# A change to a kernel

A Trainium2 kernel in raw Bass. Each change is traced through the code before it is run; then its result is given, and at the end why.

## The inputs

From the reference program:

~~~python
kernel_name = 'mk_gnn_resnorm_d2_gnn_r64_e0b596'
~~~

The reference program's inputs, by name, type and shape:

~~~text
x: float32 [100000, 32]
src: int32 [25000]
dst: int32 [25000]
edge_attr_16: float32 [25000, 16]
L0_gnn_drone_feat: float32 [64, 16]
L0_gnn_node_W: float32 [64, 32]
L0_gnn_node_b: float32 [64]
L0_gnn_drone_W: float32 [64, 16]
L0_gnn_drone_b: float32 [64]
L0_gnn_convW0: float32 [256, 64]
L0_gnn_att_src0: float32 [4, 64]
L0_gnn_att_dst0: float32 [4, 64]
L0_gnn_convb0: float32 [64]
L0_gnn_ln_g0: float32 [64]
L0_gnn_ln_b0: float32 [64]
L0_gnn_convW1: float32 [256, 64]
L0_gnn_att_src1: float32 [4, 64]
L0_gnn_att_dst1: float32 [4, 64]
L0_gnn_convb1: float32 [64]
L0_gnn_ln_g1: float32 [64]
L0_gnn_ln_b1: float32 [64]
L0_gnn_out_W: float32 [32, 64]
L0_gnn_out_b: float32 [32]
L1_gnn_W_bond: float32 [16, 1024]
L1_gnn_b_bond: float32 [1024]
L1_gnn_W_ih: float32 [96, 32]
L1_gnn_W_hh: float32 [96, 32]
L1_gnn_b_ih: float32 [96]
L1_gnn_b_hh: float32 [96]
~~~

## The kernel

This version passes the check below. Parts that the changes do not touch are left out, as marked.

~~~python
import numpy as np
import concourse.bass as bass
from concourse import mybir
from contextlib import ExitStack
F32 = mybir.dt.float32
I32 = mybir.dt.int32
ALU = mybir.AluOpType
ACT = mybir.ActivationFunctionType
AX = mybir.AxisListType
P = 128
N_NODES, N_EDGES = 100000, 25000
XF, HF, HEADS, BONDF, STEPS = 32, 64, 4, 16, 4
T = -(-N_EDGES // P)
EP = P * T
DB = -(-N_NODES // (16 * P))
NP = DB * 16 * P
NROWS = NP + EP
BT = 28
# ... lines 19 to 29 left out
K_ID, K_C64, K_C32, K_LT = (i * P for i in range(4))
K_J2, K_J4 = 4 * P, 4 * P + 2
# ... lines 32 to 37 left out
W_IH = W_XW[1] + 512
W_HH = W_IH + 3 * P
W_COL = W_HH + 3 * P
(C_NODEB, C_DRONEB, C_OUTB, C_BIHR, C_BIHZ, C_BIHN, C_BHHR, C_BHHZ, C_BHHN) = range(9)
C_CONVB, C_G, C_B = [9, 12], [10, 13], [11, 14]
# ... lines 43 to 55 left out
D_BC = [D_C0 + 1, D_C0 + 2]
D_OBC, D_EPS, D_BR, D_BZ, D_NBZ = D_C0 + 3, D_C0 + 4, D_C0 + 5, D_C0 + 6, D_C0 + 7
D_END = D_C0 + 8
def build(nc, x, src, dst, attr, consts, weights, prep, bondw, sel, out):
    ctx = ExitStack()
    with ctx:
# ... lines 62 to 83 left out
        r2 = sb("r2", T * HF)
        r3 = sb("r3", 2 * QB * 512)
        stage = sb("stage", 2 * BT * HF)
        l12 = sb("l12", 12 * T)
# ... lines 88 to 90 left out
        ps = ctx.enter_context(nc.psum_tensor("ps", [P, 8, 512], F32))
        def k(c, n=P):
            return kc[:, c:c + n]
        ident = k(K_ID)
        def col(c):
            return wt[:, W_COL + c:W_COL + c + 1]
        def dcol(c):
            return dv[:, c:c + 1]
# ... lines 99 to 102 left out
        ns_f, nl_f, pm, sm, last, ns_neg, nl_neg, pm_neg, sm_neg = (carve(T) for _ in range(9))
# ... lines 104 to 113 left out
        def barrier(eng, who, clear=()):
# ... lines 115 to 123 left out
        def phase_sems(phase, names):
            return [nc.alloc_semaphore(name=f"{phase}_{n}") for n in names.split()]
# ... lines 126 to 314 left out
        def lay(region, n):
            off[0] += n
            return region[:, off[0] - n:off[0]]
        xr, xt_b = [lay(r2, 512) for _ in range(2)], [lay(r2, 512) for _ in range(2)]
        hb, h1b, zc, sq, tn = ([lay(r2, 1024) for _ in range(2)] for _ in range(5))
# ... lines 320 to 325 left out
        x1_blk = x1_tab[0:NP, :].rearrange("(b p n) f -> b p (n f)", p=P, n=16)
        out_blk = out[0:NP, :].rearrange("(b p n) f -> b p (n f)", p=P, n=16)
        def blk(ap, b):
            return ap[bass.ds(b, 1)].rearrange("o p f -> (o p) f")
        def pairs(eng, first, n, body):
            if n - first > 1:
                with eng.Fori(first // 2, n // 2) as i:
                    body(2 * i, i, 2)
            if n % 2:
                body(n - 1, n // 2, 1)
# ... lines 336 to 339 left out
        def dense_sp(sp, first, n):
            def load(b, s):
                sp.dma_start(xr[s], blk(x_blk, b)).then_inc(dn[s], 16)
            def store(b, s):
                sp.wait_ge(dn_t1e, b + s + 3)
                sp.dma_start(blk(h1_blk, b + s), h1o[s]).then_inc(dn_st, 16)
                sp.wait_ge(dn_xe, b + s + 3)
                sp.dma_start(blk(x1_blk, b + s), x1o[s]).then_inc(dn_st, 16)
                sp.wait_ge(dn_st, 32 * b + 32 * s + 32)
                sp.sem_inc(dn_free, 1)
# ... lines 350 to 479 left out
        def dense_dve(dve, first, n, between=None):
# ... lines 481 to 564 left out
        def carry_dve(dve, ends, kk, row, op0, op1, first, reverse=False):
# ... lines 566 to 606 left out
        def gat_logits(l):
# ... lines 608 to 612 left out
            def sp_(sp):
                def load(b, slot):
                    if l == 0:
                        sp.dma_start(stg[slot].rearrange("p (d c) -> p d c", d=2),
                                     r1[:].rearrange("p (d c) -> p d c", d=2)[:, :, bass.ds(b * SB, SB)])\
                            .then_inc(s_in[slot], 16)
                    else:
                        sp.dma_start(stg[slot], r2[:, bass.ds(b * (BT * HF), BT * HF)])\
                            .then_inc(s_in[slot], 16)
                        sp.dma_start(ht[slot][:, :, :, 1, :],
                                     blk(h1d_dram, b).rearrange("p (q h c) -> p q h c", q=QB, h=2)
                                     ).then_inc(s_inh[slot], 16)
                def body(b, half, slot, ahead=True):
                    if ahead:
                        sp.wait_ge(s_l12, b + 1)
                        sp.sem_inc(s_off, 1)
                        sp.wait_ge((x_in, h1_in)[l], b + 2)
                        load(b + 1, 1 - slot)
                    sp.wait_ge(s_ht, QB * b + QB + ahead_ht)
                    sp.dma_start(blk(ht_dram[l], b), ht_flat[slot]).then_inc(s_st, 16)
                    if l == 0:
                        sp.dma_start(blk(xt_dram, b), xtb[slot]).then_inc(s_st, 16)
                    sp.wait_ge(s_st, (32 - 16 * l) * b + (32 - 16 * l))
                    sp.sem_inc(s_free, 1)
# ... lines 637 to 701 left out
        def softmax_dve(dve, l):
# ... lines 703 to 714 left out
            e, sf, mf, mr, t0, t1, tot = nar
# ... lines 716 to 743 left out
            dve.sem_inc(sx_act, 1)
# ... lines 745 to 767 left out
        def softmax_act(act, l):
            e, sf, mf, mr, t0, t1, tot = nar
# ... lines 770 to 782 left out
        def gat_values(l):
            sems = phase_sems(f"v{l}", "in0 in1 mm pr fd y")
# ... lines 785 to 788 left out
            def sp_(sp):
                def load(b, slot):
                    sp.dma_start(ht_flat[slot], blk(ht_dram[l], b)).then_inc(s_in[slot], 16)
                def body(b, half, slot):
                    sp.wait_ge(s_y, PB * b + 1)
                    load(b + 1, 1 - slot)
# ... lines 795 to 800 left out
                def body(b, half, slot):
                    pe.wait_ge(s_in[slot], 16 * half + 16)
                    for j in range(PB):
                        pe.wait_ge(s_pr, PB * b + j + 1)
                        for d in range(2):
                            m = mm(ps[:, 2 * (j % 2) + d, :], ht[slot][:, j // 2, j % 2, d, :],
                                   wt[:, W_XW[l]:W_XW[l] + 512], start=True, stop=True)
                        m.then_inc(s_mm, 1)
                loop(pe, EB, body)
            def dve_(dve):
                v = nc.vector
                def finish(b, j):
# ... lines 813 to 816 left out
                    v.tensor_reduce(y64[:, :, bass.ds(b * BT + 2 * j, 2)].rearrange("p f t -> p t f"),
                                    fold[g].rearrange("p (t h f) -> p t f h", t=2, h=HEADS),
                                    AX.X, ALU.add).then_inc(s_y, 1)
# ... lines 820 to 832 left out
                dve.sem_inc(s_pr, 2)
# ... lines 834 to 837 left out
        def tile_flags(dve, flag):
            nc.vector.tensor_copy(steps.rearrange("p (i t) -> p i t", t=T),
                                  flag.unsqueeze(1).broadcast_to([P, 16, T])).then_inc(sc, 1)
# ... lines 841 to 854 left out
        def gat_post(l):
            sems = phase_sems(f"p{l}", "in0 in1 sel tmp row tr st z zc sq v sd rs rt re r tn rl hn to oe free dma")
# ... lines 857 to 867 left out
            def sp_(sp):
                def load(b, slot):
                    if l == 0:
                        sp.dma_start(res[slot].rearrange("p (q h c) -> p q h c", q=QB, h=2),
                                     blk(ht_dram[0], b).rearrange("p (q h d c) -> p q h d c", q=QB, h=2, d=2)
                                     [:, :, :, 1, :]).then_inc(s_in[slot], 16)
                    else:
                        sp.dma_start(res[slot], blk(h1d_dram, b)).then_inc(s_in[slot], 16)
                        sp.dma_start(xin[slot].rearrange("p (q c) -> p q c", q=QB),
                                     blk(xt_dram, b).rearrange("p (q d c) -> p q d c", q=QB, d=2)
                                     [:, :, 1, :]).then_inc(s_in[slot], 16)
                def body(b, half, slot, ahead=True):
                    if ahead:
                        sp.wait_ge(s_oe, NU * b + 2)
                        load(b + 1, 1 - slot)
                    if l == 0:
                        sp.wait_ge(s_hn, NU * b + NU)
                        sp.dma_start(blk(h1d_dram, b), hout[slot]).then_inc(s_dma, 16)
                        sp.wait_ge(s_dma, 16 * b + 16)
                        sp.sem_inc(s_free, 1)
                if l == 0:
                    sp.sem_inc(s_free, 2)
                for part, c in zip(psel, (0, 1024)):
                    sp.dma_start(part, sel[0:8, c:c + part.shape[1]]).then_inc(s_sel, 16)
# ... lines 892 to 896 left out
            def pe_(pe):
                mm, tr = nc.tensor.matmul, nc.tensor.transpose
                def body(b, half, slot):
                    pe.wait_ge(s_row, b + 1)
                    for i, couple in couples:
                        w = NU * b + i
                        def stats(kk):
                            for g, q0, nq in couple:
                                pe.wait_ge(s_sq, per * w + 2 * kk + g + 1)
                                for j in range((2 - kk) * nq):
                                    c = 2 + 2 * kk
                                    m = mm(ps[:, 4 + g, c * j:c * (j + 1)], psq[g][:, j * P:(j + 1) * P],
                                           k((K_J2, K_J4)[kk], c), start=True, stop=True)
                                m.then_inc(s_v, 1)
                            for g, q0, nq in couple:
                                pe.wait_ge(s_rs, per * w + 2 * kk + g + 1)
                                tr(ps[0:4 * nq, 4 + g, P:2 * P], prs[g][:, 0:4 * nq], ident).then_inc(s_rt, 1)
# ... lines 914 to 920 left out
                        for g, q0, nq in couple:
                            pe.wait_ge(s_oe, w + g + 1)
                            for j in range(2 * nq):
                                c = (2 * q0 + j) * P
                                t = tr(ps[:, g, j * P:(j + 1) * P], stg[slot][:, c:c + P], ident)
# ... lines 926 to 931 left out
                        for g, q0, nq in couple:
                            pe.wait_ge(s_hn, w + g + 1)
                            ho = hout[slot][:, q0 * 256:(q0 + nq) * 256]
                            if l == 0:
                                for j in range(2 * nq):
                                    t = tr(ps[:, 6 + g, j * P:(j + 1) * P], ho[:, j * P:(j + 1) * P], ident)
                                t.then_inc(s_to, 1)
                            else:
# ... lines 940 to 942 left out
                                mm(ps[:, 6 + g, 0:m], k(K_C32), xin[slot][:, q0 * P:q0 * P + m],
# ... lines 944 to 948 left out
                        if l == 1:
                            stats(1)
                            for g, q0, nq in couple:
                                pe.wait_ge(s_tn, 2 * w + 2 + g + 1)
                                for j in range(nq):
                                    t = tr(ps[:, g, j * P:(j + 1) * P], ptn[g][:, j * P:(j + 1) * P], ident)
# ... lines 955 to 957 left out
            def act_(act):
                a = nc.scalar.activation
                def body(b, half, slot):
                    for i, couple in couples:
                        w = NU * b + i
                        def stats(kk):
                            for g, q0, nq in couple:
                                act.wait_ge(s_v, per * w + 2 * kk + g + 1)
                                a(prs[g][:, 0:4 * nq], ps[:, 4 + g, 0:4 * nq], ACT.Sqrt,
                                  bias=dcol(D_EPS)).then_inc(s_sd, 1)
                            for g, q0, nq in couple:
                                act.wait_ge(s_rt, per * w + 2 * kk + g + 1)
                                a(prt[g][0:4 * nq, :], ps[0:4 * nq, 4 + g, P:2 * P],
                                  ACT.Identity).then_inc(s_re, 1)
                        for g, q0, nq in couple:
                            act.wait_ge(s_tr, w + g + 1)
                            a(pst[g][:, 0:nq * 256], ps[:, g, 0:nq * 256], ACT.Identity).then_inc(s_st, 1)
                        for g, q0, nq in couple:
                            act.wait_ge(s_z, per * w + g + 1)
                            a(psq[g][:, 0:nq * 256], ps[:, 2 + g, 0:nq * 256], ACT.Square,
                              bias=dcol(D_BC[l])).then_inc(s_sq, 1)
                            a(pzc[g][:, 0:nq * 256], ps[:, 2 + g, 0:nq * 256], ACT.Identity,
                              bias=dcol(D_BC[l])).then_inc(s_zc, 1)
                        stats(0)
                        for g, q0, nq in couple:
                            act.wait_ge(s_tn, per * w + g + 1)
                            a(ptn[g][:, 0:nq * 256], ptn[g][:, 0:nq * 256], ACT.Relu, bias=col(C_B[l]),
                              scale=col(C_G[l])).then_inc(s_rl, 1)
                        if l == 1:
                            for g, q0, nq in couple:
                                m = nq * P
                                act.wait_ge(s_z, 2 * w + 2 + g + 1)
                                a(psq[g][:, 0:m], ps[:, 6 + g, 0:m], ACT.Square,
                                  bias=dcol(D_OBC)).then_inc(s_sq, 1)
                                a(pzc[g][:, 0:m], ps[:, 6 + g, 0:m], ACT.Identity,
                                  bias=dcol(D_OBC)).then_inc(s_zc, 1)
                            stats(1)
                loop(act, EB, body)
            def dve_(dve):
                v = nc.vector
                def sums(b, slot):
                    v.tensor_tensor(ptmp.rearrange("p (t f) -> p t f", f=HF),
                                    pm[:, bass.ds(b * BT, BT)].unsqueeze(2).broadcast_to([P, BT, HF]),
                                    carry[:, 0:HF].unsqueeze(1).broadcast_to([P, BT, HF]),
# ... lines 1002 to 1006 left out
                def body(b, half, slot):
# ... lines 1008 to 1011 left out
                    for i, couple in couples:
                        w = NU * b + i
                        def norm(kk):
                            for g, q0, nq in couple:
                                dve.wait_ge(s_sd, per * w + 2 * kk + g + 1)
                                v.reciprocal(prs[g][:, 0:4 * nq], prs[g][:, 0:4 * nq]).then_inc(s_rs, 1)
                            for g, q0, nq in couple:
                                n = nq * (256, P)[kk]
                                dve.wait_ge(s_r, per * w + 2 * kk + g + 1)
                                dve.wait_ge(s_zc, per * w + 2 * kk + g + 1)
                                v.tensor_tensor(ptn[g][:, 0:n], pzc[g][:, 0:n], ps[:, 4 + g, 0:n],
                                                ALU.mult).then_inc(s_tn, 1)
                        norm(0)
                        for g, q0, nq in couple:
                            dve.wait_ge(s_rl, w + g + 1)
                            v.tensor_tensor(hout[slot][:, q0 * 256:(q0 + nq) * 256],
                                            res[slot][:, q0 * 256:(q0 + nq) * 256],
                                            ptn[g][:, 0:nq * 256], ALU.add).then_inc(s_hn, 1)
                        if l == 1:
                            norm(1)
                        for g, q0, nq in couple:
                            dve.wait_ge(s_to, w + g + 1)
                            if l == 0:
                                v.tensor_copy(r2[:, bass.ds(b * (BT * HF) + q0 * 256, nq * 256)],
                                              ps[:, 6 + g, 0:nq * 256]).then_inc(s_oe, 1)
                            else:
                                v.tensor_copy(r2[:, bass.ds(b * (BT * XF) + q0 * P, nq * P)],
                                              ps[:, g, 0:nq * P]).then_inc(s_oe, 1)
                    dve.wait_ge(s_oe, NU * b + NU + 2)
                    dve.sem_inc(rows_ready, 1)
                dve.sem_inc(s_oe, 2)
# ... lines 1043 to 1198 stand in the diff
        hd = r3[:, 0:T * XF]
        y32 = r1[:, 0:T * XF].rearrange("p (f t) -> p f t", t=T)
        ag = r1[:, T * XF:2 * T * XF]
        uw = l12[:, 0:4 * 512]
        vb = l12[:, 2048:2048 + P]
        mi = [sem(f"mi_in{s}") for s in range(2)]
        mi_tr, mi_cp, ld_bond, ld_uw = sem("mi_tr"), sem("mi_cp"), sem("ld_bond"), sem("ld_uw")
        def init_sp(sp):
            def load(b, slot):
                sp.dma_start(stg[slot].rearrange("p (d c) -> p d c", d=2),
                             r1[:].rearrange("p (d c) -> p d c", d=2)[:, :, bass.ds(b * SB, SB)])\
                    .then_inc(mi[slot], 16)
            sp.dma_start(bondv, sort_s[1:EP + 1, 2:PAY].rearrange("(p t) c -> p t c", t=T)).then_inc(ld_bond, 16)
            sp.dma_start(l12[:, 0:2176], bondw).then_inc(ld_uw, 16)
            sp.wait_ge(got_x1, 2 * ALL)
            load(0, 0)
            with sp.Fori(0, EB // 2) as i:
                for s in range(2):
                    sp.wait_ge(mi_cp, 4 * i + 2 * s + 1)
                    load(2 * i + s + 1, 1 - s)
        def init_pe(pe):
            tr = nc.tensor.transpose
            def body(b, half, slot):
                pe.wait_ge(mi[slot], 16 * half + 16)
                pe.wait_ge(mi_cp, 2 * b + 1)
                for d in range(2):
                    for q in range(QB):
                        t = tr(ps[:, 2 * d + q // 4, (q % 4) * P:(q % 4 + 1) * P],
                               stg[slot][:, d * SB + q * P:d * SB + (q + 1) * P], ident)
                t.then_inc(mi_tr, 1)
            loop(pe, EB, body)
        def init_act(act):
            a = nc.scalar.activation
            def body(b, half, slot):
                act.wait_ge(mi_tr, b + 1)
                for o, d in ((hs, 0), (hd, 1)):
                    for p, (c, n) in enumerate(PARTS):
                        last_ = a(o[:, bass.ds(b * SB + c, n)], ps[:, 2 * d + p, 0:n], ACT.Identity)
                last_.then_inc(mi_cp, 2)
            act.sem_inc(mi_cp, 1)
            loop(act, EB, body)
        mg = [sem(f"mg_in{s}") for s in range(2)]
        mg_mm, mg_v, mg_pr, mg_rd, mg_y = (sem(f"mg_{n}") for n in ("mm", "v", "pr", "rd", "y"))
        hq = [stage[:, s * SB:(s + 1) * SB] for s in range(2)]
# ... lines 1243 to 1246 left out
        def msg_sp(sp):
            def load(b, slot):
                sp.dma_start(hq[slot], hd[:, bass.ds(b * SB, SB)]).then_inc(mg[slot], 16)
            load(0, 0)
            with sp.Fori(0, EB // 2) as i:
                for s in range(2):
                    sp.wait_ge(mg_y, 2 * QB * i + QB * s + 1)
                    load(2 * i + s + 1, 1 - s)
# ... lines 1255 to 1264 left out
        def msg_dve_group(dve, m, b, q):
# ... lines 1266 to 1268 left out
            for r in range(2):
                dve.wait_ge(mg_mm, w + r + 1)
                v.tensor_tensor(
                    mprod[r].rearrange("p (t i k) -> p t i k", t=2, k=BONDF),
                    ps[:, 3 + 2 * r:5 + 2 * r, :].rearrange("p t (i k) -> p t i k", k=BONDF),
                    bondv[:, bass.ds(b * BT + 4 * q + 2 * r, 2), :].unsqueeze(2)
                    .broadcast_to([P, 2, XF, BONDF]), ALU.mult).then_inc(mg_pr, 1)
            for r in range(2):
                dve.wait_ge(mg_pr, w + r + 3)
                v.tensor_reduce(msum[:, r * 64:(r + 1) * 64],
                                mprod[r].rearrange("p (u k) -> p u k", k=BONDF), AX.X, ALU.add).then_inc(mg_rd, 1)
            dve.wait_ge(mg_v, u + 1)
            dve.wait_ge(mg_rd, w + 2)
            v.tensor_tensor(y32[:, :, bass.ds(b * BT + 4 * q, 4)].rearrange("p f t -> p t f"),
                            msum.rearrange("p (t f) -> p t f", f=XF),
                            ps[:, 7, 0:P].rearrange("p (t f) -> p t f", f=XF), ALU.add).then_inc(mg_y, 1)
            dve.wait_ge(mg_y, u + 2)
        def msg_pe(pe):
            def body(b, half, slot):
                pe.wait_ge(mg[slot], 16 * half + 16)
                for q in range(QB):
                    msg_pe_group(pe, 0, b, hq[slot], q)
            loop(pe, EB, body)
        def msg_dve(dve):
            def body(b, half, slot):
                for q in range(QB):
                    msg_dve_group(dve, 0, b, q)
            dve.sem_inc(mg_pr, 2)
            dve.sem_inc(mg_y, 1)
            loop(dve, EB, body)
        ering = [stage[:, s * SB:(s + 1) * SB] for s in range(2)]
        etmp = stage[:, 2 * SB:3 * SB]
# ... lines 1301 to 1303 left out
        r_tmp, r_row, r_st, r_free = (sem(f"r_{n}") for n in ("tmp", "row", "st", "free"))
        def form_rows(dve, b, slot, tmp, row, before):
            v = nc.vector
            v.tensor_tensor(etmp.rearrange("p (t f) -> p t f", f=XF),
                            pm_s[:, bass.ds(b * BT, BT)].unsqueeze(2).broadcast_to([P, BT, XF]),
                            carry[:, 0:XF].unsqueeze(1).broadcast_to([P, BT, XF]), ALU.mult).then_inc(tmp, 1)
            dve.wait_ge(tmp, before + b + 1)
            v.tensor_tensor(ering[slot].rearrange("p (t f) -> p t f", f=XF),
                            y32[:, :, bass.ds(b * BT, BT)].rearrange("p f t -> p t f"),
                            etmp.rearrange("p (t f) -> p t f", f=XF), ALU.add).then_inc(row, 1)
            dve.wait_ge(row, before + b + 1)
        def rows_dve(dve, m):
            def body(b, half, slot):
                dve.wait_ge(r_free, EB * m + b + 1)
                form_rows(dve, b, slot, r_tmp, r_row, EB * m)
            if m == 0:
                dve.sem_inc(r_free, 2)
            loop(dve, EB, body)
            dve.wait_ge(r_free, EB * (m + 1) + 2)
        def rows_sp(sp, m):
            def body(b, half, slot):
                sp.wait_ge(r_row, EB * m + b + 1)
                sp.dma_start(agg_tab[0:EP, :].rearrange("(p t) f -> p (t f)", t=T)
                             [:, bass.ds(b * SB, SB)], ering[slot]).then_inc(r_st, 16)
                sp.wait_ge(r_st, 16 * EB * m + 16 * b + 16)
                sp.sem_inc(r_free, 1)
            loop(sp, EB, body)
            sp.sem_inc(agg_stored, 1)
        es = {n: sem(f"e_{n}") for n in ("tmp", "row", "tr", "at", "mm", "rz", "u", "n", "dc", "h")}
        def srcgru_pe(pe, m):
            s = es
            mm, tr = nc.tensor.matmul, nc.tensor.transpose
            def body(b, half, slot):
# ... lines 1337 to 1344 left out
                for p, (c, n) in enumerate(PARTS):
# ... lines 1346 to 1348 left out
                    for g in range(2):
                        mm(ps[:, 4 * p + g, 0:n], gate(W_IH, g), e_at[p], start=True, stop=False)
                        mm(ps[:, 4 * p + g, 0:n], gate(W_HH, g), h, start=False, stop=True).then_inc(s["mm"], 1)
                    mm(ps[:, 4 * p + 2, 0:n], gate(W_HH, 2), h, start=True, stop=True).then_inc(s["mm"], 1)
# ... lines 1353 to 1355 left out
        def srcgru_act(act, m):
            s = es
            a = nc.scalar.activation
            def body(b, half, slot):
                for p, (c, n) in enumerate(PARTS):
                    w = 2 * EB * m + 2 * b + p
                    act.wait_ge(s["tr"], w + 1)
                    a(e_at[p], ps[:, 4 * p + 3, 0:n], ACT.Identity).then_inc(s["at"], 1)
                for p, (c, n) in enumerate(PARTS):
                    w = 2 * EB * m + 2 * b + p
                    act.wait_ge(s["mm"], 4 * w + 1)
                    a(e_r[p], ps[:, 4 * p, 0:n], ACT.Sigmoid, bias=dcol(D_BR)).then_inc(s["rz"], 1)
                    act.wait_ge(s["mm"], 4 * w + 2)
                    a(e_z[p], ps[:, 4 * p + 1, 0:n], ACT.Sigmoid, bias=dcol(D_BZ)).then_inc(s["rz"], 1)
                for p, (c, n) in enumerate(PARTS):
                    act.wait_ge(s["u"], 2 * EB * m + 2 * b + p + 1)
                    a(e_n[p], e_u[p], ACT.Tanh, bias=col(C_BIHN)).then_inc(s["n"], 1)
            loop(act, EB, body)
        def new_input(dve, s, w, p, hn, inp, dc):
            n = PARTS[p][1]
            dve.wait_ge(s["mm"], 4 * w + 3)
            dve.wait_ge(s["rz"], 2 * w + 1)
            nc.vector.scalar_tensor_tensor(out=e_u[p], in0=ps[:, hn, 0:n], scalar=col(C_BHHN),
                                           in1=e_r[p], op0=ALU.add, op1=ALU.mult).then_inc(s["dc"], 1)
            dve.wait_ge(s["dc"], dc)
            dve.wait_ge(s["mm"], 4 * w + 4)
            nc.vector.tensor_tensor(e_u[p], e_u[p], ps[:, inp, 0:n], ALU.add).then_inc(s["u"], 1)
        def new_state(dve, s, w, p, old, new, dc):
            v = nc.vector
            dve.wait_ge(s["n"], w + 1)
            v.tensor_tensor(e_d[p], old, e_n[p], ALU.subtract).then_inc(s["dc"], 1)
            dve.wait_ge(s["dc"], dc)
            dve.wait_ge(s["rz"], 2 * w + 2)
            v.tensor_tensor(e_d[p], e_d[p], e_z[p], ALU.mult).then_inc(s["dc"], 1)
            dve.wait_ge(s["dc"], dc + 1)
            v.tensor_tensor(new, e_d[p], e_n[p], ALU.add).then_inc(s["h"], 1)
        def srcgru_dve(dve, m):
            def body(b, half, slot):
                form_rows(dve, b, slot, es["tmp"], es["row"], EB * m)
                for p in range(2):
                    new_input(dve, es, 2 * EB * m + 2 * b + p, p, 4 * p + 2, 4 * p + 3,
                              6 * EB * m + 6 * b + p + 1)
                for p, (c, n) in enumerate(PARTS):
                    h = hs[:, bass.ds(b * SB + c, n)]
                    new_state(dve, es, 2 * EB * m + 2 * b + p, p, h, h, 6 * EB * m + 6 * b + 2 * p + 3)
            if m == 0:
                dve.sem_inc(es["h"], 2)
            loop(dve, EB, body)
        ed = {n: sem(f"d_{n}") for n in ("in0", "in1", "tr", "at", "mm", "rz", "u", "n", "dc", "h", "st", "free")}
        fring = [stage[:, (2 + s) * SB:(3 + s) * SB] for s in range(2)]
        def dst_sp(sp, m):
            s = ed
            def load(b, slot):
                sp.wait_ge(agg_in, EB * m + b + 1)
                sp.dma_start(fring[slot], ag[:, bass.ds(b * SB, SB)]).then_inc(s[f"in{slot}"], 16)
            def body(b, slot, ahead=True):
                sp.wait_ge(s["h"], 2 * EB * m + 2 * b + 4)
                sp.dma_start(hd[:, bass.ds(b * SB, SB)], hq[slot]).then_inc(s["st"], 16)
                sp.wait_ge(s["st"], 16 * EB * m + 16 * b + 16)
                sp.sem_inc(s["free"], 1)
                if ahead:
                    load(b + 2, slot)
# ... lines 1418 to 1425 left out
        def dst_msg(eng, gru, msg):
            def body(b, half, slot):
                before = gru(b, half, slot)
                for q in range(QB):
                    if before[q]:
                        before[q]()
                    msg(b - 1, 1 - slot, q)
# ... lines 1433 to 1440 left out
        def dst_pe(pe, m):
            s = ed
            mm, tr = nc.tensor.matmul, nc.tensor.transpose
            def gru(b, half, slot):
                def parts(p):
# ... lines 1446 to 1455 left out
                    def r_z():
                        pe.wait_ge(s["at"], w + 1)
                        for g in range(2):
                            mm(ps[:, g, 0:n], gate(W_IH, g), e_at[p], start=True, stop=False)
                            mm(ps[:, g, 0:n], gate(W_HH, g), h, start=False, stop=True).then_inc(s["mm"], 1)
                    def new():
                        mm(ps[:, 2, 0:n], gate(W_HH, 2), h, start=True, stop=True).then_inc(s["mm"], 1)
                        pe.wait_ge(s["rz"], 2 * w + 1)
                        mm(ps[:, 0, 0:n], gate(W_IH, 2), e_at[p], start=True, stop=True).then_inc(s["mm"], 1)
# ... lines 1465 to 1471 left out
        def dst_act(act, m):
            s = ed
            a = nc.scalar.activation
            def body(b, half, slot):
                for p, (c, n) in enumerate(PARTS):
                    w = 2 * EB * m + 2 * b + p
                    act.wait_ge(s["tr"], w + 1)
                    a(e_at[p], ps[:, 0, 0:n], ACT.Identity).then_inc(s["at"], 1)
                    act.wait_ge(s["mm"], 4 * w + 1)
                    a(e_r[p], ps[:, 0, 0:n], ACT.Sigmoid, bias=dcol(D_BR)).then_inc(s["rz"], 1)
                    act.wait_ge(s["mm"], 4 * w + 2)
                    a(e_z[p], ps[:, 1, 0:n], ACT.Sigmoid, bias=dcol(D_BZ)).then_inc(s["rz"], 1)
                    act.wait_ge(s["u"], w + 2)
                    a(e_n[p], e_u[p], ACT.Tanh, bias=col(C_BIHN)).then_inc(s["n"], 1)
            loop(act, EB, body)
        def dst_dve(dve, m):
            s = ed
            def gru(b, half, slot):
                def parts(p):
                    c, n = PARTS[p]
                    w = 2 * EB * m + 2 * b + p
                    def first():
                        new_input(dve, s, w, p, 2, 0, 3 * w + 1)
                    def second():
                        if p == 0:
                            dve.wait_ge(s["free"], EB * m + b + 1)
# ... lines 1498 to 1500 left out
            if m == 0:
                dve.sem_inc(s["u"], 1)
                dve.sem_inc(s["h"], 2)
                dve.sem_inc(s["free"], 2)
# ... lines 1505 to 1507 left out
        fs = {n: sem(f"f_{n}") for n in ("ld", "y", "c", "zc", "sq", "v", "sd", "rs", "rt", "re", "r", "o", "to",
# ... lines 1509 to 1515 left out
        def final_sp(sp):
            sp.dma_start(fsel, sel[:, 1024:1536]).then_inc(fs["ld"], 16)
            sp.dma_start(x1s, xs_dram).then_inc(fs["ld"], 16)
        def final_pe(pe):
            mm, tr = nc.tensor.matmul, nc.tensor.transpose
            def body(b, half, slot):
                for p, (c, n) in enumerate(PARTS):
                    w = 2 * b + p
                    pe.wait_ge(fs["y"], w + 1)
                    mm(ps[:, 4 * p, 0:n], k(K_C32), e_u[p], start=True, stop=True).then_inc(fs["c"], 1)
                for p, (c, n) in enumerate(PARTS):
                    w = 2 * b + p
                    pe.wait_ge(fs["sq"], w + 1)
# ... lines 1529 to 1532 left out
                for p, (c, n) in enumerate(PARTS):
                    pe.wait_ge(fs["rs"], 2 * b + p + 1)
                    tr(ps[0:n // XF, 4 * p + 1, P:2 * P], f_rs[p], ident).then_inc(fs["rt"], 1)
                for p, (c, n) in enumerate(PARTS):
                    pe.wait_ge(fs["re"], 2 * b + p + 1)
# ... lines 1538 to 1551 left out
            def body(b, half, slot):
                for p, (c, n) in enumerate(PARTS):
                    act.wait_ge(fs["c"], 2 * b + p + 1)
                    a(e_z[p], ps[:, 4 * p, 0:n], ACT.Square).then_inc(fs["sq"], 1)
                    a(e_r[p], ps[:, 4 * p, 0:n], ACT.Identity).then_inc(fs["zc"], 1)
                for p, (c, n) in enumerate(PARTS):
                    act.wait_ge(fs["v"], 2 * b + p + 1)
                    a(f_rs[p], ps[:, 4 * p + 1, 0:n // XF], ACT.Sqrt, bias=dcol(D_EPS)).then_inc(fs["sd"], 1)
                for p, (c, n) in enumerate(PARTS):
                    act.wait_ge(fs["rt"], 2 * b + p + 1)
                    a(f_rt[p], ps[0:n // XF, 4 * p + 1, P:2 * P], ACT.Identity).then_inc(fs["re"], 1)
# ... lines 1563 to 1591 left out
        def _(sp):
# ... lines 1593 to 1596 left out
            barrier(sp, "sp", dense_sems)
# ... lines 1598 to 1605 left out
            barrier(sp, "sp", gru_sems)
# ... lines 1607 to 1621 left out
        def _(pe):
# ... lines 1623 to 1653 left out
        def _(act):
# ... lines 1655 to 1677 left out
        def _(dve):
# ... lines 1679 to 1714 left out
        def _(pool):
# ... lines 1716 to 1795 left out
def kernel(**inputs):
# ... lines 1797 to 1821 left out
        for to, name, at in ((at_s, "src", (0,)), (at_d1, "dst", (4, 8)), (at_d2, "src", (8,))):
# ... lines 1823 to 1848 left out
    sel = np.concatenate([diag(np.ones((1, 64), f4), 16), diag(np.ones((1, 32), f4), 16)], 1)
# ... lines 1850 to 1862 left out
~~~

## The check

Each version is built for the chip and then run in the instruction-level simulator with its race detector on. The run must end, and the outputs must be finite and agree with the reference within bounds. A version can fail by a data race, a semaphore race, a deadlock, NaN or inf, wrong values, a read of memory that it has not written, or a refusal by the build. The simulator fills memory that was never written with NaN and refuses most reads of bytes that still belong to an earlier tile.

## Change 1, to the kernel above

~~~diff
--- before.py
+++ after.py
@@ -1043,156 +1043,247 @@
                 loop(dve, EB, body)
             return sp_, pe_, act_, dve_, sems
         off[0] = 0
-        gxr, gx, gh, g_r, g_z, g_w, g_u, g_n, g_d, go = ([lay(r2, 512) for _ in range(2)] for _ in range(10))
-        gru_sems = phase_sems("q", "in0 in1 sel tr x mm rz u n zh dc h y c zc sq v sd rs rt re r o to oe free st")
-        gi = gru_sems[0:2]
-        (q_sel, q_tr, q_x, q_mm, q_rz, q_u, q_n, q_zh, q_dc, q_h, q_y, q_c, q_zc, q_sq, q_v, q_sd, q_rs, q_rt, q_re,
-         q_r, q_o, q_to, q_oe, q_free, q_st) = gru_sems[2:]
-        qsel = l12[0:16, 0:512]
-        table = stage[:, 0:2]
-        qrs = [g_n[s][:, 0:16] for s in range(2)]
-        qrt = [g_n[s][0:16, P:2 * P] for s in range(2)]
+        gxr, gxa, gxb, gh, g_r, g_z, g_u, g_y = ([lay(r2, 512) for _ in range(3)] for _ in range(8))
+        gx = [gxa, gxb]
+        g_v, g_s = lay(r2, 48), lay(r2, 48)
+        g_o = [stage[:, s * 512:(s + 1) * 512] for s in range(3)]
+        g_q = stage[:, 1536:2048]
+        gru_sems = phase_sems("q", "in0 in1 in2 tr x mr mn mz r z n u zh m h y c e sq v sd rs o st free")
+        gi = gru_sems[0:3]
+        (q_tr, q_x, q_mr, q_mn, q_mz, q_r, q_z, q_n, q_u, q_zh, q_m, q_h, q_y, q_c, q_e, q_sq, q_v, q_sd, q_rs,
+         q_o, q_st, q_free) = gru_sems[3:]
         phase_over(gru_sems)
+        FULL = DB // 3
+        TRIPS = -(-DB // 3)
+        LOOPED = (FULL - 5) // 2
         def gate(w, g):
             return wt[:, w + g * P:w + (g + 1) * P]
+        def slots(t):
+            return 3 if not isinstance(t, int) or t < FULL else DB - 3 * FULL if t < TRIPS else 0
+        def gru_phases(eng, phase):
+            for t in range(3):
+                phase(t, t % 2)
+            with eng.Fori(0, LOOPED) as i:
+                phase(2 * i + 3, 1)
+                phase(2 * i + 4, 0)
+            for t in range(2 * LOOPED + 3, TRIPS + 1):
+                phase(t, t % 2)
+        def spread(t, first):
+            n, gap = slots(t), 2 if slots(t) == 3 else 1
+            return {first + gap * s: s for s in range(3)} if n else {}
         def dgru_sp(sp):
-            def load(b, slot):
-                sp.dma_start(gxr[slot], blk(x1_blk, b)).then_inc(gi[slot], 16)
-            def body(b, i, ns):
-                for s in range(ns):
-                    sp.wait_ge(q_oe, b + s + 2 + 1)
-                    sp.dma_start(blk(out_blk, b + s), go[s]).then_inc(q_st, 16)
-                    sp.wait_ge(q_st, 16 * b + 16 * s + 16)
-                    sp.sem_inc(q_free, 1)
-            sp.dma_start(qsel, sel[:, 1024:1536]).then_inc(q_sel, 16)
+            def load(t, s):
+                sp.dma_start(gxr[s], blk(x1_blk, 3 * t + s)).then_inc(gi[s], 16)
+            def store(t, s):
+                sp.wait_ge(q_o, 3 * t + s + 1)
+                sp.dma_start(blk(out_blk, 3 * t + s), g_o[s]).then_inc(q_st, 16)
+            def phase(t, par):
+                after = 3 if not isinstance(t, int) else slots(t + 2)
+                for s in range(after):
+                    sp.wait_ge(q_tr, 3 * t + 3 + s + 1)
+                    load(t + 2, s)
+                if isinstance(t, int) and t == 0:
+                    return
+                before = 3 if not isinstance(t, int) else slots(t - 1)
+                for s in range(before):
+                    store(t - 1, s)
+                sp.wait_ge(q_st, 48 * t - 48 + 16 * before)
+                sp.sem_inc(q_free, before)
             sp.wait_ge(put_x1, ALL)
-            sp.sem_inc(q_free, 2)
-            load(0, 0)
-            load(1, 1)
-            with sp.Fori(0, DB // 2 - 1) as i:
-                sp.wait_ge(q_tr, 2 * i + 2)
-                load(2 * i + 2, 0)
-                load(2 * i + 3, 1)
-                body(2 * i, i, 2)
-            sp.wait_ge(q_tr, DB - 1)
-            load(DB - 1, 0)
-            body(DB - 3, DB // 2 - 1, 2)
-            body(DB - 1, DB // 2, 1)
+            for s in range(3):
+                load(0, s)
+            for s in range(3):
+                sp.wait_ge(q_tr, s + 1)
+                load(1, s)
+            gru_phases(sp, phase)
             sp.sem_inc(out_done, 1)
         def dgru_pe(pe):
             mm, tr = nc.tensor.matmul, nc.tensor.transpose
-            def body(b, i, ns):
-                for s in range(ns):
-                    pe.wait_ge(gi[s], 16 * i + 16)
-                    pe.wait_ge(q_oe, b + s + 1)
-                    for j in range(4):
-                        t = tr(ps[:, 6 + s, j * P:(j + 1) * P], gxr[s][:, j * P:(j + 1) * P], ident)
-                    t.then_inc(q_tr, 1)
-                for st in range(STEPS):
-                    for s in range(ns):
-                        c = 8 * i + ns * st + s
-                        if st == 0:
-                            pe.wait_ge(q_x, b + s + 1)
-                        else:
-                            pe.wait_ge(q_h, c - ns + 1)
-                        for g in (1, 0, 2):
-                            mm(ps[:, 3 * s + g, :], gate(W_HH, g), (gx if st == 0 else gh)[s],
-                               start=True, stop=True).then_inc(q_mm, 1)
-                for s in range(ns):
-                    pe.wait_ge(q_y, b + s + 1)
-                    mm(ps[:, 3 * s, :], k(K_C32), g_u[s], start=True, stop=True).then_inc(q_c, 1)
-                for s in range(ns):
-                    pe.wait_ge(q_sq, b + s + 1)
-                    for j in range(4):
-                        m = mm(ps[:, 3 * s + 1, 4 * j:4 * j + 4], g_z[s][:, j * P:(j + 1) * P], k(K_J4, 4),
-                               start=True, stop=True)
-                    m.then_inc(q_v, 1)
-                for s in range(ns):
-                    pe.wait_ge(q_rs, b + s + 1)
-                    tr(ps[0:16, 3 * s + 1, P:2 * P], qrs[s], ident).then_inc(q_rt, 1)
-                for s in range(ns):
-                    pe.wait_ge(q_re, b + s + 1)
-                    for j in range(4):
-                        m = mm(ps[:, 3 * s + 1, j * P:(j + 1) * P], qsel[:, j * P:(j + 1) * P], qrt[s],
-                               start=True, stop=True)
-                    m.then_inc(q_r, 1)
-                for s in range(ns):
-                    pe.wait_ge(q_o, b + s + 1)
-                    for j in range(4):
-                        t = tr(ps[:, 6 + s, j * P:(j + 1) * P], g_d[s][:, j * P:(j + 1) * P], ident)
-                    t.then_inc(q_to, 1)
-            pe.wait_ge(q_sel, 16)
-            pairs(pe, 0, DB, body)
+            def head(t, s):
+                pe.wait_ge(gi[s], 16 * t + 16)
+                if not isinstance(t, int) or t or s:
+                    pe.wait_ge(q_x, 3 * t + s)
+                for j in range(4):
+                    x_ = tr(ps[:, 6, j * P:(j + 1) * P], gxr[s][:, j * P:(j + 1) * P], ident)
+                x_.then_inc(q_tr, 1)
+            def centre(t, s):
+                pe.wait_ge(q_y, 3 * t + s + 1)
+                if not isinstance(t, int) or t or s:
+                    pe.wait_ge(q_sq, 3 * t + s)
+                for j in range(4):
+                    x_ = mm(ps[:, 7, j * P:(j + 1) * P], g_y[s][:, j * P:(j + 1) * P], k(K_C32),
+                            start=True, stop=True)
+                x_.then_inc(q_c, 1)
+            def phase(t, par):
+                n = slots(t)
+                first = isinstance(t, int) and t == 0
+                heads = {2: 0, 4: 1, 6: 2} if slots(t + 1) == 3 else {2: 0} if slots(t + 1) else {}
+                centres = {} if first else spread(t, 1 if n == 3 else 0)
+                def z(m):
+                    s = m % n
+                    pe.wait_ge(q_r, 12 * t + m + 1)
+                    mm(ps[:, 2 * s, :], gate(W_HH, 1), gx[par][s] if m < n else gh[s], start=True, stop=True)\
+                        .then_inc(q_mz, 1)
+                for m in range(STEPS * n):
+                    s = m % n
+                    if m and n > 1:
+                        z(m - 1)
+                    if m < n:
+                        pe.wait_ge(q_x, 3 * t + s + 1)
+                        if not first:
+                            pe.wait_ge(q_h, 12 * t + m - 2)
+                    else:
+                        pe.wait_ge(q_h, 12 * t + m - n + 1)
+                    h = gx[par][s] if m < n else gh[s]
+                    mm(ps[:, 2 * s, :], gate(W_HH, 0), h, start=True, stop=True).then_inc(q_mr, 1)
+                    mm(ps[:, 2 * s + 1, :], gate(W_HH, 2), h, start=True, stop=True).then_inc(q_mn, 1)
+                    if n == 1:
+                        z(m)
+                    if m in centres:
+                        centre(t - 1, centres[m])
+                    if m in heads:
+                        head(t + 1, heads[m])
+                if n > 1:
+                    z(STEPS * n - 1)
+                if not n:
+                    for s in range(slots(t - 1)):
+                        centre(t - 1, s)
+            for s in range(3):
+                head(0, s)
+            gru_phases(pe, phase)
         def dgru_act(act):
             a = nc.scalar.activation
-            def body(b, i, ns):
-                a(table[:, 0:1], dcol(D_EPS), ACT.Sigmoid)
-                for s in range(ns):
-                    act.wait_ge(q_tr, b + s + 1)
-                    a(gx[s], ps[:, 6 + s, :], ACT.Identity).then_inc(q_x, 1)
-                for st in range(STEPS):
-                    for s in range(ns):
-                        c = 8 * i + ns * st + s
-                        act.wait_ge(q_mm, 3 * c + 1)
-                        a(g_z[s], ps[:, 3 * s + 1, :], ACT.Sigmoid, bias=dcol(D_BZ)).then_inc(q_rz, 1)
-                        a(g_w[s], ps[:, 3 * s + 1, :], ACT.Sigmoid, bias=dcol(D_NBZ), scale=-1.0)\
-                            .then_inc(q_rz, 1)
-                        act.wait_ge(q_mm, 3 * c + 2)
-                        a(g_r[s], ps[:, 3 * s, :], ACT.Sigmoid, bias=dcol(D_BR)).then_inc(q_rz, 1)
-                    for s in range(ns):
-                        c = 8 * i + ns * st + s
-                        act.wait_ge(q_u, c + 1)
-                        a(g_n[s], g_u[s], ACT.Tanh, bias=col(C_BIHN)).then_inc(q_n, 1)
-                a(table[:, 1:2], dcol(D_EPS), ACT.Sqrt)
-                for s in range(ns):
-                    act.wait_ge(q_c, b + s + 1)
-                    a(g_z[s], ps[:, 3 * s, :], ACT.Square).then_inc(q_sq, 1)
-                    a(g_r[s], ps[:, 3 * s, :], ACT.Identity).then_inc(q_zc, 1)
-                for s in range(ns):
-                    act.wait_ge(q_v, b + s + 1)
-                    a(qrs[s], ps[:, 3 * s + 1, 0:16], ACT.Sqrt, bias=dcol(D_EPS)).then_inc(q_sd, 1)
-                for s in range(ns):
-                    act.wait_ge(q_rt, b + s + 1)
-                    a(qrt[s], ps[0:16, 3 * s + 1, P:2 * P], ACT.Identity).then_inc(q_re, 1)
-            pairs(act, 0, DB, body)
+            def head(t, par, s):
+                act.wait_ge(q_tr, 3 * t + s + 1)
+                if not isinstance(t, int) or t > 1:
+                    act.wait_ge(q_y, 3 * t + s - 5)
+                a(gx[par][s], ps[:, 6, :], ACT.Identity).then_inc(q_x, 1)
+            def centre(t, s):
+                act.wait_ge(q_c, 3 * t + s + 1)
+                if not isinstance(t, int) or t:
+                    act.wait_ge(q_free, 3 * t + s - 2)
+                a(g_o[s], ps[:, 7, :], ACT.Identity).then_inc(q_e, 1)
+                if not isinstance(t, int) or t or s:
+                    act.wait_ge(q_v, 3 * t + s)
+                a(g_q, ps[:, 7, :], ACT.Square).then_inc(q_sq, 1)
+            def root(t, n):
+                act.wait_ge(q_v, 3 * t + n)
+                a(g_v[:, 0:16 * n], g_v[:, 0:16 * n], ACT.Sqrt, bias=dcol(D_EPS), scale=1.0 / XF).then_inc(q_sd, 1)
+            def phase(t, par):
+                n = slots(t)
+                first = isinstance(t, int) and t == 0
+                heads = {3: 0, 5: 1, 7: 2} if slots(t + 1) == 3 else {3: 0} if slots(t + 1) else {}
+                centres = {} if first else spread(t, 2 if n == 3 else 0)
+                def z(m):
+                    act.wait_ge(q_mz, 12 * t + m + 1)
+                    a(g_z[m % n], ps[:, 2 * (m % n), :], ACT.Sigmoid, bias=dcol(D_BZ)).then_inc(q_z, 1)
+                for m in range(STEPS * n):
+                    s = m % n
+                    if m == (8 if n == 3 else 3) and not first:
+                        root(t - 1, 3)
+                    if m and n > 1:
+                        z(m - 1)
+                    act.wait_ge(q_mr, 12 * t + m + 1)
+                    a(g_r[s], ps[:, 2 * s, :], ACT.Sigmoid, bias=dcol(D_BR)).then_inc(q_r, 1)
+                    if n == 1:
+                        z(m)
+                    if m in centres:
+                        centre(t - 1, centres[m])
+                    if m in heads:
+                        head(t + 1, 1 - par, heads[m])
+                    act.wait_ge(q_u, 12 * t + m + 1)
+                    a(g_u[s], g_u[s], ACT.Tanh, bias=col(C_BIHN)).then_inc(q_n, 1)
+                if n > 1:
+                    z(STEPS * n - 1)
+                if not n:
+                    for s in range(slots(t - 1)):
+                        centre(t - 1, s)
+                    root(t - 1, slots(t - 1))
+            for s in range(3):
+                head(0, 0, s)
+            gru_phases(act, phase)
         def dgru_dve(dve):
             v = nc.vector
-            def body(b, i, ns):
-                for st in range(STEPS):
-                    for s in range(ns):
-                        c = 8 * i + ns * st + s
-                        h = (gx if st == 0 else gh)[s]
-                        dve.wait_ge(q_rz, 3 * c + 1)
-                        if st:
-                            dve.wait_ge(q_h, c - ns + 1)
-                        v.tensor_tensor(g_z[s], g_z[s], h, ALU.mult).then_inc(q_zh, 1)
-                        dve.wait_ge(q_mm, 3 * c + 3)
-                        dve.wait_ge(q_rz, 3 * c + 3)
-                        v.scalar_tensor_tensor(out=g_u[s], in0=ps[:, 3 * s + 2, :], scalar=col(C_BHHN),
-                                               in1=g_r[s], op0=ALU.add, op1=ALU.mult).then_inc(q_u, 1)
-                    for s in range(ns):
-                        c = 8 * i + ns * st + s
-                        dve.wait_ge(q_n, c + 1)
-                        v.tensor_tensor(g_d[s], g_w[s], g_n[s], ALU.mult).then_inc(q_dc, 1)
-                        dve.wait_ge(q_dc, c + 1)
-                        dve.wait_ge(q_zh, c + 1)
-                        v.tensor_tensor(gh[s], g_d[s], g_z[s], ALU.add).then_inc(q_h, 1)
-                for s in range(ns):
-                    dve.wait_ge(q_h, 8 * i + ns * (STEPS - 1) + s + 1)
-                    v.tensor_tensor(g_u[s], gx[s], gh[s], ALU.add).then_inc(q_y, 1)
-                for s in range(ns):
-                    dve.wait_ge(q_sd, b + s + 1)
-                    v.reciprocal(qrs[s], qrs[s]).then_inc(q_rs, 1)
-                for s in range(ns):
-                    dve.wait_ge(q_r, b + s + 1)
-                    dve.wait_ge(q_zc, b + s + 1)
-                    v.tensor_tensor(g_d[s], g_r[s], ps[:, 3 * s + 1, :], ALU.mult).then_inc(q_o, 1)
-                for s in range(ns):
-                    dve.wait_ge(q_to, b + s + 1)
-                    dve.wait_ge(q_free, b + s + 1)
-                    v.tensor_copy(go[s], ps[:, 6 + s, :]).then_inc(q_oe, 1)
-            dve.sem_inc(q_oe, 2)
-            pairs(dve, 0, DB, body)
+            def spreads(t, s):
+                dve.wait_ge(q_sq, 3 * t + s + 1)
+                v.tensor_reduce(g_v[:, 16 * s:16 * s + 16], g_q.rearrange("p (n f) -> p n f", f=XF),
+                                AX.X, ALU.add).then_inc(q_v, 1)
+            def inverse(t, n):
+                dve.wait_ge(q_sd, t + 1)
+                v.reciprocal(g_s[:, 0:16 * n], g_v[:, 0:16 * n]).then_inc(q_rs, 1)
+            def scaled(t, s):
+                dve.wait_ge(q_rs, t + 1)
+                dve.wait_ge(q_e, 3 * t + s + 1)
+                o = g_o[s].rearrange("p (n f) -> p n f", f=XF)
+                v.tensor_tensor(o, o, g_s[:, 16 * s:16 * s + 16].unsqueeze(2).broadcast_to([P, 16, XF]),
+                                ALU.mult).then_inc(q_o, 1)
+            def phase(t, par):
+                n = slots(t)
+                first = isinstance(t, int) and t == 0
+                vars_ = {} if first else spread(t, 3 if n == 3 else 0)
+                inv = 9 if n == 3 else 3
+                def old(m):
+                    return gx[par][m % n] if m < n else gh[m % n]
+                def kept(m):
+                    dve.wait_ge(q_z, 12 * t + m + 1)
+                    dve.wait_ge(q_u, 12 * t + m + 1)
+                    v.tensor_tensor(g_r[m % n], g_z[m % n], old(m), ALU.mult).then_inc(q_zh, 1)
+                def fresh(m):
+                    dve.wait_ge(q_n, 12 * t + m + 1)
+                    v.scalar_tensor_tensor(out=g_u[m % n], in0=g_z[m % n], scalar=1.0, in1=g_u[m % n],
+                                           op0=ALU.subtract, op1=ALU.mult).then_inc(q_m, 1)
+                def state(m):
+                    dve.wait_ge(q_zh, 12 * t + m + 1)
+                    dve.wait_ge(q_m, 12 * t + m + 1)
+                    v.tensor_tensor(gh[m % n], g_r[m % n], g_u[m % n], ALU.subtract).then_inc(q_h, 1)
+                def total(m):
+                    s = m % n
+                    dve.wait_ge(q_h, 12 * t + m + 1)
+                    if not first:
+                        dve.wait_ge(q_c, 3 * t + s - 2)
+                    v.tensor_tensor(g_y[s], gx[par][s], gh[s], ALU.add).then_inc(q_y, 1)
+                last = STEPS * n - 1
+                for m in range(STEPS * n):
+                    s = m % n
+                    if m and n > 1:
+                        kept(m - 1)
+                        fresh(m - 1)
+                    dve.wait_ge(q_mn, 12 * t + m + 1)
+                    dve.wait_ge(q_r, 12 * t + m + 1)
+                    v.scalar_tensor_tensor(out=g_u[s], in0=ps[:, 2 * s + 1, :], scalar=col(C_BHHN), in1=g_r[s],
+                                           op0=ALU.add, op1=ALU.mult).then_inc(q_u, 1)
+                    if n == 1:
+                        kept(m)
+                        fresh(m)
+                        state(m)
+                    elif m:
+                        state(m - 1)
+                    if m == last and n == 3:
+                        total(m - 2)
+                    if m in vars_:
+                        spreads(t - 1, vars_[m])
+                    if m == inv and not first:
+                        inverse(t - 1, 3)
+                    if not first and n == 3 and m >= inv:
+                        scaled(t - 1, m - inv)
+                    elif m == inv and not first:
+                        for s_ in range(3):
+                            scaled(t - 1, s_)
+                if n == 3:
+                    kept(last)
+                    fresh(last)
+                    total(last - 1)
+                    state(last)
+                    total(last)
+                elif n == 1:
+                    total(last)
+                else:
+                    for s in range(slots(t - 1)):
+                        spreads(t - 1, s)
+                    inverse(t - 1, slots(t - 1))
+                    for s in range(slots(t - 1)):
+                        scaled(t - 1, s)
+            gru_phases(dve, phase)
         hs = r2[:, T * XF:2 * T * XF]
         work = r2[:, T * BONDF:T * XF]
         bondv = r2[:, 0:T * BONDF].rearrange("p (t c) -> p t c", c=BONDF)
~~~

### Trace

1. Hunks in order.
 - Layout: eight triples of 512 columns in `r2`, plus `g_v`, `g_s` of 48. `g_o` and `g_q` go to `stage[:, 0:2048]`, and `l12` is no longer used.
 - Semaphores: 25 names replace 27.
 - Schedule: `slots`, `gru_phases`, `spread`.
 - SP: loads `gxr[0..2]`, stores `g_o`, counts `q_st`, `q_free`.
 - PE: r and z in bank 2s, n in bank 2s+1, head transposes in bank 6, centring in bank 7.
 - ACT: sigmoids, tanh, `head`, `centre`, `root`.
 - DVE: `kept`, `fresh`, `state`, `total`, `spreads`, `inverse`, `scaled`.

2. Sizes. T = 196, so `r2` has 196·64 = 12544 columns. The layout takes 24·512 + 96 = 12384, which fits. `stage` has 2·28·64 = 3584 columns, and 2048 are used. The unpack takes three for `gi` and 22 names for the 22 remaining semaphores, in the same order.

3. Schedule. DB = ceil(100000/2048) = 49, FULL = 16, TRIPS = 17, LOOPED = 5. Phases 0, 1, 2 come first, then the loop gives t = 3..12 with parity 1, 0, then 13..17. `slots(16)` = 1 and `slots(17)` = 0. Inside the loop the furthest lookahead is t+2 = 14, a full trip, so the symbolic answer 3 is right. The head of 16 comes from unrolled phase 15.

4. Arithmetic. `fresh` makes (z−1)·n, and `state` makes z·h − (z−1)·n = z·h + (1−z)·n, the old update. `centre` now has `g_y` as stationary operand: g_y.T @ C32 returns node-major rows, so the back-transpose vanishes. This needs C32 symmetric; its builder is left out, but a centring matrix I − 1/32 per block is symmetric. The four `start=True` matmuls write disjoint columns of bank 7 and none accumulates, so the bit clearing that the Trainium skill's PSUM page describes costs nothing. The variance is the sum of 32 squares with `scale=1.0 / XF`, and the bias is still `D_EPS`.

5. SP. `load(t + 2, s)` waits `q_tr` ≥ 3t+3+s+1, the count of head (t+1, s), so `gxr[s]` is free and the prior load on `gi[s]` was consumed. t = 14: `load(16, 0)` waits 46, head (15,0), the 46th. Stores of t−1 wait their own `q_o`, then `q_st` ≥ 48t−48+16·before: 48 at t = 1, 784 = 16·49 at t = 17. Three stores share `q_st`, but the wait takes their full sum, so no partial completion can meet it.

6. Is `g_o[s]` overwritten during its store? ACT `centre(t,s)` waits `q_free` ≥ 3t+s−2. `q_free` moves in threes and reads 3t only after SP phase t has stored t−1. For t = 1 the waits 1, 2, 3 all need SP phase 1. For t = 16 the wait is 46, which needs 48. `if not isinstance(t, int) or t: act.wait_ge(q_free, ...)` closes it. `scaled` waits `q_e`, and the store waits `q_o`.

7. Banks 2s and 2s+1. Step m ≥ 3 waits `q_h` ≥ 12t+m−2, which is `state(m-3)`. That state waited `q_zh`, whose `kept` waited `q_z`, so ACT has read z. `q_m` leads through `q_n` to `q_u`, so DVE has read the n bank. The z matmul waits `q_r`, so r was read. At t ≥ 1, m = 0 the wait is 12t−2, state 9 of t−1, the same slot. At t = 16 it is 190 = 15·12+10, slot 0. At t = 16, m = 1, `12 * t + m - n + 1` is 193, that trip's first state. No bank conflict.

8. SBUF reuse. `kept` overwrites `g_r` after waiting `q_u`. The next ACT write of `g_r` follows `q_mr`, which followed `q_h` of the state that read it; `g_z` goes the same way through `q_mz`. Does `kept(m)` read `gh` stale, since the old explicit DVE wait on `q_h` is gone? The Trainium skill's Vector page warns that program order does not make such a read safe. Here `q_z` ≥ 12t+m+1 comes from ACT after `q_mz`, from PE after its wait for `state(m-3)`. The write is complete, so the chain replaces the removed wait.

9. Parity of `gx`. Head of t writes `gx[t%2][s]` after `q_y` ≥ 3t+s−5, which is `total(t-2, s)`. It is the last reader, and `kept` and PE reads precede it through `q_h`. Totals come out as s = 0 at m = 11, then 1, then 2, matching the counts. `g_y[s]` is rewritten only after `q_c` ≥ 3t+s−2, centre (t−1, s); at t = 16 that is 46, centre (15,0).

10. Bank 7, `g_q`, `g_v`, `g_s`. PE `centre` waits `q_sq` ≥ 3t+s. The earlier Identity read is on ACT's strict FIFO ahead of that Square. Square waits `q_v` ≥ 3t+s, so `g_q` was reduced. `root` waits all sums, `inverse` waits `q_sd` ≥ t+1, `scaled` waits `q_rs`. The following trip's `spreads` come after `inverse` on the DVE queue, only a write after a completed-in-order read. Each reduce writes its 16 columns before `root` reads 16n. Bank 6 is guarded by `q_x` ≥ 3t+s.

11. Does the interleave deadlock? Middle phase t, say 7:
 - PE m=1 issues centre 0, ACT m=2 copies it, DVE m=3 reduces it.
 - PE m=3 centre 1 needs `q_sq` from ACT m=2, which needs PE only through m=2.
 - ACT m=4 needs `q_v` from DVE m=3, which needs ACT only through r(3) and tanh(2).
 - ACT m=8 `root` precedes z(7) and needs `spreads` from DVE m=7. That needs z(6), r(7), tanh(6), all already issued.
 - DVE m=9 `inverse` needs `root` of ACT m=8.
 - PE head 1 at m=4 needs ACT head 0 at m=3, where r(3) needs PE m=3. No edge points forward.

12. Pipeline tail of a phase. PE z(11), ACT z(11), then DVE `kept`, `fresh`, `total(10)`, `state(11)`, `total(11)`. PE of the next phase needs state 9, 10, 11 at m = 0, 1, 2, none of which needs the next phase's work.

13. Phase 16, one slot. PE m=0: r, n, z(0), centre (15,0). ACT m=0: r, z, centre, tanh. DVE m=0: gate, kept, fresh, state, spreads (15,0). ACT m=1 centre (15,1) needs `q_v` ≥ 46, DVE m=0, which needs only tanh(0). ACT m=3 `root(15, 3)` needs 48, reached at DVE m=2. DVE m=3 inverts and scales three. Phase 17: `centre(16,0)`, `q_v` ≥ 49, `q_sd` ≥ 17, one store. Total counts are 49 blocks and 17 roots. It ends.

14. First phase. Prologue heads 0..2 alternate PE and ACT over bank 6, `load(1, s)` waits `q_tr` s+1, and `first` drops exactly the waits with no earlier trip. The lowest computed threshold elsewhere is 1 (`3 * t + s - 5` at t = 2, s = 0), never negative.

15. Operands. `scalar=1.0`, float `scale`, and the broadcast second operand in `scaled` are plain fp32 forms, and all SBUF inputs start at partition 0. Whether another queue touches `stage[:, 0:2048]` during this phase depends on the left-out barriers and pool body; the printed message-phase users follow the GRU stage. No printed line conflicts.

16. Weighing. No count, bank or buffer fails. The riskiest new access is `kept` reading `gh` without its own `q_h` wait. `dve.wait_ge(q_z, 12 * t + m + 1)` closes it through PE's `q_h` wait. What remains is the unseen ownership of `stage`. The forecast is that the version passes.

Verdict before the run: it passes the check (chance of passing: 84 in 100).

### Result

The version passed the check. It also gave the right result on a Trainium2 chip.

## Why change 1 passed

A near version failed with a semaphore race:

~~~text
SemaphoreRace: SP (I-672) waits for semaphore $192 q_st >= 16, which can be met by SP (I-666) (incremented it to 16) and also by SP (I-670) (incremented it to 48): on hardware the wait may pass after either.
~~~

From that version to this one:

~~~diff
--- before.py
+++ after.py
@@ -1088,7 +1088,6 @@
                 for s in range(before):
                     store(t - 1, s)
-                for s in range(before):
-                    sp.wait_ge(q_st, 48 * t - 48 + 16 * (s + 1))
-                    sp.sem_inc(q_free, 1)
+                sp.wait_ge(q_st, 48 * t - 48 + 16 * before)
+                sp.sem_inc(q_free, before)
             sp.wait_ge(put_x1, ALL)
             for s in range(3):
@@ -1228,4 +1227,5 @@
                 def kept(m):
                     dve.wait_ge(q_z, 12 * t + m + 1)
+                    dve.wait_ge(q_u, 12 * t + m + 1)
                     v.tensor_tensor(g_r[m % n], g_z[m % n], old(m), ALU.mult).then_inc(q_zh, 1)
                 def fresh(m):
~~~

The easiest place to break was the SP store phase of the new three-slot schedule. `store` issues up to three DMAs that all increment `q_st`, and `q_free` then lets ACT overwrite `g_o`.

The near version issued the stores and then waited `48 * t - 48 + 16 * (s + 1)` for each slot. At t = 1 its first wait is `q_st >= 16`. The message says SP (I-666), which incremented it to 16, and SP (I-670), which incremented it to 48, can both meet that wait. These are likely the first and third stores of the trip. A count of 16 therefore does not show that `g_o[0]` has been read out.

This version waits once for `48 * t - 48 + 16 * before`: 48 at t = 1 and 784 at t = 17. Only the full sum of everything issued gives that value, and only then does `sp.sem_inc(q_free, before)` run.

The deciding rule comes from the message. The Trainium skill's DMA page agrees: DMAs in flight on one semaphore can fill each other's counts.

The message does not concern the other differing line, the `q_u` wait in `kept`. By the code, it orders the gate's read of `g_r` before `kept` overwrites it. Removing that wait alone: not run.

The trace in hindsight. The forecast was right. Step 5 decided it: the wait "takes their full sum", and step 6 carried that through `q_free` to `g_o`. A claim in step 4 is false: it says that the new centring "needs C32 symmetric". The old path made C32.T @ g_u and transposed it back, which carries the centring as g_u.T @ C32, the same product as the new g_y.T @ C32, so the centring carries over whether or not C32 is symmetric. Step 10 closed `g_v` on "a completed-in-order read", an assumption. The printed chain is stronger: `spreads(t, s)` needs `q_sq`, whose ACT `centre` first waits `q_free`, which follows the stores, `q_o` and `q_rs`, so `inverse(t - 1)` has completed. Step 15 left the ownership of `stage` to left-out barriers. The simulator and chip passes give no sign of trouble there.

To carry over. When a change puts several DMAs in flight on one semaphore, check that each wait counts every increment issued so far, except those ordered after the increments that it counts. When it moves an in-place overwrite such as `g_r`, find the wait that orders the earlier read before it.
